# A change to a kernel

A Trainium2 kernel in raw Bass. Each change is traced through the code before it is run; then its result is given, and at the end why.

## The inputs

From the reference program:

~~~python
kernel_name = 'mk_prb_d1_jaxref_r8_79b53e'
~~~

The reference program's inputs, by name, type and shape:

~~~text
L0_attn_x: float32 [8, 256, 128]
L0_attn_norm_g: float32 [128]
L0_attn_norm_b: float32 [128]
L0_attn_Wq: float32 [128, 1024]
L0_attn_Wkv: float32 [128, 2048]
L0_attn_q_scale: float32 [64]
L0_attn_k_scale: float32 [64]
L0_attn_null_kv: float32 [16, 4, 64]
L0_attn_Wout: float32 [1024, 128]
L0_ffn_sg_w: float32 [256, 128]
L0_ffn_su_w: float32 [256, 128]
L0_ffn_sd_w: float32 [128, 256]
L0_ffn_router_w: float32 [8, 128]
L0_ffn_routing_bias: float32 [8]
L0_ffn_wg: float32 [8, 256, 128]
L0_ffn_wu: float32 [8, 256, 128]
L0_ffn_wd: float32 [8, 128, 256]
~~~

## The kernel

This version passes the check below. Parts that the changes do not touch are left out, as marked.

~~~python
from contextlib import ExitStack
import concourse.bass as bass
from concourse import mybir
F32 = mybir.dt.float32
F32R = mybir.dt.float32r
BF16 = mybir.dt.bfloat16
I32 = mybir.dt.int32
U32 = mybir.dt.uint32
ALU = mybir.AluOpType
ACT = mybir.ActivationFunctionType
AX = mybir.AxisListType
P = 128
BATCH, SEQ, DIM = 8, 256, 128
HEADS, DH, NNULL = 16, 64, 2
INNER = HEADS * DH
E, I, TOPK = 8, 256, 2
NT = BATCH * SEQ // P
TB = SEQ // P
PAIRS = HEADS // 2
K0 = NNULL + P
K1 = NNULL + SEQ
KS = K0 + K1
SIM_SCALE = 8.0
LN_EPS = 1e-5
L2_EPS2 = 1e-24
MASKED = -1e30
SLOPES = [2.0 ** (-0.5 * (h + 1)) for h in range(HEADS)]
MU = 8
SLOT_TILES = -(-(NT * TOPK + E - 1) // MU) * MU
SLOTS = SLOT_TILES * P
DRAIN = 9
TURNS = SLOT_TILES // MU
RX, RY, RH = 8, 4, 4
def build(nc, a, out):
    with ExitStack() as ctx:
        def sb(name, shape, dt=F32):
            return ctx.enter_context(nc.sbuf_tensor(name, shape, dt))
        def sem(name):
            return ctx.enter_context(nc.semaphore(name))
        bank = [ctx.enter_context(nc.psum_tensor(f"bank{i}", [P, 512], F32)) for i in range(8)]
        xg_dram = nc.dram_tensor("slot_x", [SLOTS, DIM], F32).ap()
        yg_dram = nc.dram_tensor("slot_y", [SLOTS, DIM], F32).ap()
        xn1T = sb("xn1T", [P, NT * P])
        xn2T = sb("xn2T", [P, NT * P])
# ... lines 45 to 55 left out
        kdim = sb("kdim", [P, 1])
# ... lines 57 to 60 left out
        mhalf = sb("mhalf", [P, 64])
        rslope = sb("rslope", [P, HEADS])
# ... lines 63 to 66 left out
        kT = arena_a[:, 0:HEADS * K1].rearrange("p (h k) -> p h k", k=K1)
        v = arena_a[:, HEADS * K1:HEADS * K1 + TB * INNER].rearrange("p (t d) -> p t d", d=INNER)
        qT = arena_a[:, HEADS * K1 + TB * INNER:HEADS * K1 + TB * INNER + PAIRS * SEQ].rearrange("p (c q) -> p c q", q=SEQ)
        arena_b = sb("arena_b", [P, 11008])
        at = [0]
        def carve(n):
            at[0] += n
            return arena_b[:, at[0] - n:at[0]]
# ... lines 75 to 87 left out
        ktok = [carve(INNER) for _ in range(2)]
        qtok = [carve(INNER) for _ in range(2)]
        sqb = [carve(512) for _ in range(2)]
        sim = [carve(KS) for _ in range(2)]
        prob = carve(4 * KS).rearrange("p (h k) -> p h k", k=KS)
        th = carve(I)
        hs = carve(2 * I).rearrange("p (c q) -> p c q", q=SEQ)
        yT = carve(SEQ)
        xres = carve(TB * DIM).rearrange("p (t d) -> p t d", d=DIM)
        yg = carve(TB * TOPK * DIM).rearrange("p (t c d) -> p t c d", c=TOPK, d=DIM)
        z0, z1, z2 = (carve(TB * DIM).rearrange("p (t d) -> p t d", d=DIM) for _ in range(3))
        assert at[0] <= 11008
        probT = [sb(f"probT{i}", [P, 3 * P]) for i in range(2)]
        arena_r = sb("arena_r", [P, 3072], F32R)
        rt = [0]
        def carve_r(n):
            rt[0] += n
            return arena_r[:, rt[0] - n:rt[0]]
        mxT, mhT = ([[carve_r(n), carve_r(n)] for _ in range(r)] for n, r in ((P, RH), (I, 2)))
        rt[0] = 0
        xs1, xs2 = ([carve_r(SEQ), carve_r(SEQ)] for _ in range(2))
# ... lines 109 to 111 left out
        pnT = sb("pnT", [96, SEQ], F32R)
# ... lines 113 to 116 left out
        ssq, ssm, rpow, rnorm = ([sb(f"{n}{i}", [P, HEADS // 2]) for i in range(2)] for n in ("ssq", "ssm", "rpow", "rnorm"))
        xs_late = [sb(f"xs_late{i}", [P, SEQ], F32R) for i in range(2)]
        slot_now = sb("slot_now", [P, TB, TOPK], I32)
        w_now = sb("w_now", [P, TB, TOPK])
# ... lines 121 to 124 left out
        def three_d(n, m):
            at[0] += n * m
            return scratch[:, at[0] - n * m:at[0]].rearrange("p (n m) -> p n m", m=m)
# ... lines 128 to 154 left out
        S = {n: sem(n) for n in [
# ... lines 156 to 170 left out
        filled = [sem(f"side{i}_filled") for i in range(2)]
        left = [sem(f"side{i}_left") for i in range(2)]
        m_out = [sem(f"m_out{r}") for r in range(RY)]
        def bc(ap, n):
            return ap.unsqueeze(2).to_broadcast([ap.shape[0], ap.shape[1], n])
        def front(ap, n):
            return ap.unsqueeze(1).to_broadcast([ap.shape[0], n, ap.shape[1]])
        def staged(first, drain, steps, lag):
            return {st: st - lag for st in steps if (not first or st >= lag) and (not drain or st < lag)}
        side = [bank[5], bank[7]]
        JOBS = [[(0, "next", "kq", 0, 1, 0), (2, "next", "kq", 0, 1, 1), (4, "next", "kq", 0, 0, 0), (6, "next", "kq", 0, 0, 1),
                 (8, "next", "kq", 1, 1, 0), (10, "next", "kq", 1, 1, 1), (12, "next", "kq", 1, 0, 0), (14, "next", "kq", 1, 0, 1)],
                [(0, "own", "tr", 1, 1, 0), (1, "own", "tr", 1, 1, 1), (2, "own", "tr", 1, 0, 0), (3, "prev", "pn", 0, 0, 0),
# ... lines 184 to 186 left out
        PARTS = {"ahead": ("next",), "first": ("next", "own"), "mid": ("next", "own", "prev"),
                 "last": ("own", "prev"), "drain": ("prev",)}
        def jobs(part, b, s, banks=(1, 0)):
            found = []
            for i in banks:
                def count(of_part, until=HEADS):
                    return sum(1 for job in JOBS[i] if job[0] < until and job[1] in PARTS[of_part])
                for at_step, whose, kind, c, w, t in JOBS[i]:
                    if at_step != s or whose not in PARTS[part]:
                        continue
                    n = count(part, s)
                    if part != "ahead":
                        n = n + count("ahead")
                        if part != "first":
                            n = n + count("first") - count("mid")
                            if part == "drain":
                                n = n + count("last") - count("mid")
                            n = b * count("mid") + n
                    found.append((kind, c, w, t, i, n))
            return found
        def nth(c, w, t):
            return 4 * c + 2 * (1 - w) + t
        def head_at(part, s, lag):
            h = s - lag
            return h if (("own" if h >= 0 else "prev") in PARTS[part] and part != "ahead") else None
# ... lines 212 to 218 left out
        EARLY = 4
        def settled(eng):
            eng.sem_inc(g.passed, 1)
# ... lines 222 to 268 left out
        def _(pool):
# ... lines 270 to 301 left out
            pool.wait_ge(g.n_sm, 1)
            gp.tensor_tensor(nr[:], nsm[:], mhalf[0:32, 0:1], ALU.pow).then_inc(g.n_r, 1)
            pool.wait_ge(g.slots_ready, 1)
            pool.wait_ge(g.zero_in, 16 * (SLOT_TILES * DIM // 1280))
            for k in range(NT):
                for c in range(TOPK):
                    pool.indirect_dma_start(xg_dram, bass.IndirectOffsetOnAxis(ap=slot[:, k, c:c + 1], axis=0),
                                            xn1[:, k, :], None).then_inc(g.scattered, 16)
            pool.wait_ge(g.scattered, 16 * NT * TOPK)
            pool.wait_ge(g.t_ev, 8)
            gp.memset(arena_a[:, 0:HEADS * K1], 0.0).then_inc(g.kt_zero, 1)
            for r in range(RY):
                pool.wait_ge(m_out[r], 16 * (SLOT_TILES // RY))
            def entry(part, b):
                whose = PARTS[part]
                for s in range(HEADS if part != "drain" else DRAIN):
                    h = head_at(part, s, 2)
                    if h is not None:
                        pool.wait_ge(g.rd, HEADS * b + h + 1)
                        settled(pool)
                        pr = prob[:, h % 4, K0:KS]
                        gp.tensor_scalar(pr, pr, rden[:, h % HEADS, 1:2], None, ALU.mult).then_inc(g.pn1, 1)
                    if h is not None and h % 2:
                        p = h // 2
                        pool.wait_ge(g.pn0, HEADS * b + h + 1)
                        pool.wait_ge(g.pn1, HEADS * b + h + 1)
                        if p == 0 and part != "first":
                            pool.wait_ge(g.pn_hi, 2 * b)
                        settled(pool)
                        q = p % PAIRS
                        two = prob[:, h % 4 - 1:h % 4 + 1, :]
                        for t, c0 in ((0, 0), (1, K0)):
                            gp.tensor_copy(pnull[:, t, 4 * q:4 * q + 4].rearrange("p (h n) -> p h n", n=2),
                                           two[:, :, c0:c0 + NNULL]).then_inc(g.pnc, 1)
                    for kind, c, w, t, i, n in jobs(part, b, s):
                        if kind == "kq":
                            j = nth(c, w, t)
                            nb = b + 1
                            pool.wait_ge(g.ssm_ready, 8 * nb + j + 1)
                            if w == 0:
                                gp.tensor_tensor(rnorm[j % 2][:], ssm[j % 2][:], mhalf[:, 0:HEADS // 2],
                                                 ALU.pow).then_inc(g.r_ready, 1)
                            else:
                                gp.tensor_tensor(rpow[j % 2][:], ssm[j % 2][:], mhalf[:, 0:HEADS // 2],
                                                 ALU.pow).then_inc(g.pw, 1)
                                pool.wait_ge(g.pw, 4 * nb + 2 * c + t + 1)
                                gp.tensor_tensor(rnorm[j % 2][:], rpow[j % 2][:], rslope[:, c * 8:c * 8 + 8],
                                                 ALU.mult).then_inc(g.r_ready, 1)
                    if s == 10 and "own" in whose:
                        pool.wait_ge(g.fin, b + 1)
                        settled(pool)
                        gp.tensor_copy(slot_now[:], slot[:, bass.ds(b * TB, TB), :]).then_inc(g.now, 1)
                        gp.tensor_copy(w_now[:], wts[:, bass.ds(b * TB, TB), :]).then_inc(g.now, 1)
                        pool.wait_ge(g.now, 2 * b + 2)
                        settled(pool)
                        for t in range(TB):
                            for c in range(TOPK):
                                pool.indirect_dma_start(yg[:, t, c, :], None, yg_dram,
                                                        bass.IndirectOffsetOnAxis(ap=slot_now[:, t, c:c + 1], axis=0)
                                                        ).then_inc(g.gath, 16)
            entry("ahead", -1)
            entry("first", 0)
# ... lines 364 to 368 left out
        def _(act):
# ... lines 370 to 377 left out
            def split_group(n):
                srcs, dst, _ = groups[n]
                w = len(srcs) * P
                act.wait_ge(g.w_ps, n + 1)
                sc.activation(dst[0], bank[n % EARLY][:, 0:w], ACT.Copy).then_inc(g.w_hi, 1)
# ... lines 383 to 453 left out
            for half in range(2):
                r = slice(half * DH, half * DH + DH)
                sc.activation(kT[r, half:HEADS:2, 0:NNULL],
                              nkT[r, :].rearrange("p (q c) -> p q c", c=4)[:, :, 2 * half:2 * half + 2],
                              ACT.Copy).then_inc(g.kt_null, 1)
            for r in range(RY):
                act.wait_ge(m_out[r], 16 * (SLOT_TILES // RY))
            def entry(part, b):
                whose = PARTS[part]
                nb = b + 1
                for s in range(HEADS if part != "drain" else DRAIN):
                    if s == 0 and "next" in whose:
                        for xT, xs in ((xn2T, xs2), (xn1T, xs1)):
                            sc.activation(xs[0], xT[:, bass.ds(nb * SEQ, SEQ)], ACT.Copy).then_inc(g.xhi, 1)
                    h = head_at(part, s, 5)
                    if h is not None and h % 2:
                        p = h // 2
                        act.wait_ge(g.pvd, PAIRS * b + p + 1)
                        if part != "first" or p >= 2:
                            act.wait_ge(g.oread, PAIRS * b + p - 1)
                        sc.activation(oT[p % 2][0], opair, ACT.Copy).then_inc(g.ohi, 1)
                    h = head_at(part, s, 1)
                    if h is not None:
                        if part != "first" or h >= 4:
                            act.wait_ge(g.ptps, HEADS * b + h - 3)
                            act.wait_ge(g.pnc, 2 * (PAIRS * b + h // 2 - 1))
                        act.wait_ge(g.ttr, TB * (HEADS * b + h + 1))
                        for t, c in ((0, slice(0, K0)), (1, slice(K0, KS))):
                            sc.activation(prob[:, h % 4, c], sim[h % 2][:, c], ACT.Exp, scale=-1.0,
# ... lines 483 to 485 left out
                    if h is not None and h % 2 == 0:
                        act.wait_ge(g.ptps, HEADS * b + h + 1)
                        if part != "first" or h >= 2:
                            act.wait_ge(g.pvd, PAIRS * b + h // 2)
                        sc.activation(probT[0][:], bank[2][:, 0:3 * P], ACT.Copy).then_inc(g.ptev_a, 1)
                    for kind, c, w, t, i, n in jobs(part, b, s):
                        if kind != "yt":
                            act.wait_ge(filled[i], n + 1)
                        if kind == "kq":
                            j = nth(c, w, t)
                            if part != "ahead" or j >= 2:
                                act.wait_ge(g.kqn, 8 * nb + j - 1)
                            sc.activation(sqb[j % 2], side[i][:], ACT.Square).then_inc(g.ksq, 1)
                        if kind == "tr":
                            if c == 0 and part != "ahead":
                                act.wait_ge(g.sps, HEADS * b + HEADS // 2)
                            if c == 1 and part != "first":
                                act.wait_ge(g.sps, HEADS * b)
                            tt = slice(t * P, (t + 1) * P)
                            if w == 0:
                                for half in range(2):
                                    r = slice(half * DH, half * DH + DH)
                                    ins = sc.activation(kT[r, 8 * c + half:8 * c + 8:2, NNULL + t * P:NNULL + (t + 1) * P],
                                                        side[i][r, :].rearrange("p (q k) -> p q k", k=P), ACT.Copy,
                                                        scale=kdim[r, 0:1])
                            else:
                                ins = sc.activation(qT[:, 4 * c:4 * c + 4, tt],
                                                    side[i][:].rearrange("p (q k) -> p q k", k=P), ACT.Copy)
                            ins.then_inc(g.kq_ev, 1)
                            act.wait_ge(g.kq_ev, 8 * (nb if c == 0 else b) + nth(c, w, t) + 1)
                            act.sem_inc(left[i], 1)
                        if kind == "v":
                            if c == 0 and part != "ahead":
                                act.wait_ge(g.pvd, PAIRS * b + PAIRS // 2)
                            if c == 1 and part != "first":
                                act.wait_ge(g.pvd, PAIRS * b)
                            sc.activation(v[:, t, c * 512:(c + 1) * 512], side[i][:], ACT.Copy).then_inc(g.vev, 1)
                            act.wait_ge(g.vev, 4 * (nb if c == 0 else b) + 2 * c + t + 1)
                            act.sem_inc(left[i], 1)
                        if kind == "sh":
                            if part != "first" or c:
                                act.wait_ge(g.sh_h, 2 * b + c)
                            sc.activation(th, side[i][:, 0:SEQ], ACT.Tanh, scale=0.5).then_inc(g.sh_th, 1)
                        if kind == "pn":
                            for r in (0, 64):
                                sc.activation(pnT[r:r + 32, :], side[i][0:32, 0:SEQ], ACT.Copy).then_inc(g.pn_hi, 1)
                    if s == 6 and "prev" in whose:
                        act.wait_ge(g.oread, PAIRS * b)
                        act.wait_ge(g.fin, b)
                        sc.activation(yT, bank[6][:, 0:SEQ], ACT.Copy).then_inc(g.yev, 1)
                    if s in (10, 11) and "own" in whose:
                        c = s - 10
                        act.wait_ge(g.sh_h, 2 * b + c + 1)
                        if part != "first":
                            act.wait_ge(g.shd, b)
                        sc.activation(hss[0][:, c * SEQ:(c + 1) * SEQ], hs[:, c, :], ACT.Copy).then_inc(g.sh_hi, 1)
                    if s == 3 and "own" in whose:
                        sc.activation(xs_late[0][:], xn1T[:, bass.ds(b * SEQ, SEQ)], ACT.Copy).then_inc(g.late_hi, 1)
# ... lines 544 to 550 left out
        def _(dve):
            ve = nc.vector
            chain = [0]
            def link(ins):
                chain[0] += 1
                ins.then_inc(g.chain, 1)
                dve.wait_ge(g.chain, chain[0])
            def split_group(n):
                srcs, dst, _ = groups[n]
                w = len(srcs) * P
                dve.wait_ge(g.w_hi, n + 1)
                ve.tensor_tensor(dst[1], bank[n % EARLY][:, 0:w], dst[0].bitcast(F32), ALU.subtract).then_inc(g.w_lo, 1)
# ... lines 563 to 636 left out
            def turn(it, first, drain, steps=range(MU)):
                xs, hs, mid = (staged(first, drain, steps, lag) for lag in (0, 4, 2))
                for st in steps:
# ... lines 640 to 653 left out
                    if st in mid:
# ... lines 655 to 663 left out
                        ve.scalar_tensor_tensor(out=mh[j % RH], in0=mga[j % 2], scalar=0.5, in1=ps[:, I:2 * I],
                                                op0=ALU.mult, op1=ALU.mult).then_inc(g.m_h, 1)
            turn(0, True, False)
            with dve.Fori(1, TURNS) as it:
# ... lines 668 to 673 left out
            def entry(part, b):
                whose = PARTS[part]
                nb = b + 1
                for s in range(HEADS if part != "drain" else DRAIN):
                    if s == 0 and "next" in whose:
                        for i, (xT, xs) in enumerate(((xn2T, xs2), (xn1T, xs1))):
                            dve.wait_ge(g.xhi, 2 * nb + i + 1)
                            ve.tensor_tensor(xs[1], xT[:, bass.ds(nb * SEQ, SEQ)], xs[0].bitcast(F32),
                                             ALU.subtract).then_inc(g.xlo, 1)
                    h = head_at(part, s, 0)
                    if h is not None:
                        dve.wait_ge(g.sps, HEADS * b + h + 1)
                        if part != "first" or h >= 2:
                            dve.wait_ge(g.exp, TB * (HEADS * b + h - 1))
                        settled(dve)
                        for t, c in ((0, slice(0, K0)), (1, slice(K0, KS))):
# ... lines 690 to 699 left out
                    if h is not None:
                        dve.wait_ge(g.exp, TB * (HEADS * b + h + 1))
                        ve.reciprocal(rden[:, h % HEADS, :], den[:, h % HEADS, :]).then_inc(g.rd, 1)
                        dve.wait_ge(g.rd, HEADS * b + h + 1)
                        pr0 = prob[:, h % 4, 0:K0]
                        ve.tensor_scalar(pr0, pr0, rden[:, h % HEADS, 0:1], None, ALU.mult).then_inc(g.pn0, 1)
                    h = head_at(part, s, 3)
                    if h is not None and h % 2:
                        dve.wait_ge(g.ptps, HEADS * b + h + 1)
                        if part != "first" or h >= 2:
                            dve.wait_ge(g.pvd, PAIRS * b + h // 2)
                        ve.tensor_copy(probT[1][:], bank[3][:, 0:3 * P]).then_inc(g.ptev_d, 1)
                    for kind, c, w, t, i, n in jobs(part, b, s - 1):
                        if kind == "kq":
                            j = nth(c, w, t)
                            dve.wait_ge(g.r_ready, 8 * nb + j + 1)
                            if part != "ahead":
                                dve.wait_ge(g.kq_ev, 8 * b + j + 1)
                            dst = (qtok if w else ktok)[t][:, c * 512:(c + 1) * 512]
                            ve.tensor_tensor(dst.rearrange("p (h d) -> p h d", d=DH),
                                             side[i][:].rearrange("p (h d) -> p h d", d=DH), bc(rnorm[j % 2][:], DH),
                                             ALU.mult).then_inc(g.kqn, 1)
                            dve.wait_ge(g.kqn, 8 * nb + j + 1)
                            dve.sem_inc(left[i], 1)
                        if kind == "sh":
                            dve.wait_ge(g.sh_th, 2 * b + c + 1)
                            ve.scalar_tensor_tensor(out=th, in0=th, scalar=1.0, in1=side[i][:, 0:SEQ],
                                                    op0=ALU.add, op1=ALU.mult).then_inc(g.sh_a, 1)
                            dve.wait_ge(g.sh_a, 2 * b + c + 1)
                            ve.scalar_tensor_tensor(out=hs[:, c, :], in0=th, scalar=0.5, in1=side[i][:, SEQ:2 * SEQ],
                                                    op0=ALU.mult, op1=ALU.mult).then_inc(g.sh_h, 1)
                            dve.wait_ge(g.sh_h, 2 * b + c + 1)
                            dve.sem_inc(left[i], 1)
                        if kind == "pn":
                            dve.wait_ge(g.pn_hi, 2 * b)
                            ve.tensor_tensor(pnT[32:64, :], side[i][0:32, 0:SEQ], pnT[0:32, :].bitcast(F32),
                                             ALU.subtract).then_inc(g.pn_lo, 1)
                            dve.wait_ge(g.pn_lo, b)
                            dve.sem_inc(left[i], 1)
                        if kind == "yt":
                            dve.wait_ge(filled[i], n + 1)
                            dve.wait_ge(g.res_in, 16 * b)
                            dve.wait_ge(g.gath, 16 * TB * TOPK * b)
                            dve.wait_ge(g.stored, 16 * b)
                            ve.tensor_tensor(z0, side[i][:, 0:SEQ].rearrange("p (t d) -> p t d", d=DIM), xres,
                                             ALU.add).then_inc(g.zc, 1)
                            for k, (src, dst) in enumerate(((z0, z1), (z1, z2))):
                                dve.wait_ge(g.zc, 2 * b - 1 + k)
                                if k == 0:
                                    dve.sem_inc(left[i], 1)
                                for tt in range(TB):
                                    ins = ve.scalar_tensor_tensor(out=dst[:, tt, :], in0=yg[:, tt, k, :],
                                                                  scalar=w_now[:, tt, k:k + 1], in1=src[:, tt, :],
                                                                  op0=ALU.mult, op1=ALU.add)
                                ins.then_inc(g.zc if k == 0 else g.fin, 1)
                    for kind, c, w, t, i, n in jobs(part, b, s):
                        if kind == "kq":
                            j = nth(c, w, t)
                            dve.wait_ge(g.ksq, 8 * nb + j + 1)
                            ve.reduce_sum(ssq[j % 2][:], sqb[j % 2].rearrange("p (h d) -> p h d", d=DH), AX.X).then_inc(g.red, 1)
                            dve.wait_ge(g.red, 8 * nb + j + 1)
                            ve.tensor_scalar(ssm[j % 2][:], ssq[j % 2][:], L2_EPS2, None, ALU.max).then_inc(g.ssm_ready, 1)
                    if s in (10, 11) and "own" in whose:
                        c = s - 10
                        dve.wait_ge(g.sh_hi, 2 * b + c + 1)
                        ve.tensor_tensor(hss[1][:, c * SEQ:(c + 1) * SEQ], hs[:, c, :],
                                         hss[0][:, c * SEQ:(c + 1) * SEQ].bitcast(F32), ALU.subtract).then_inc(g.sh_lo, 1)
                    if s == 3 and "own" in whose:
                        dve.wait_ge(g.late_hi, b + 1)
                        ve.tensor_tensor(xs_late[1][:], xn1T[:, bass.ds(b * SEQ, SEQ)], xs_late[0][:].bitcast(F32),
                                         ALU.subtract).then_inc(g.late_lo, 1)
            entry("ahead", -1)
            entry("first", 0)
# ... lines 773 to 779 left out
            def three(dst, lhs, rhs, first, last):
                te.matmul(dst, lhs[0], rhs[0], start=first, stop=False)
                te.matmul(dst, lhs[1], rhs[0], start=False, stop=False)
                return te.matmul(dst, lhs[0], rhs[1], start=False, stop=last)
            def transpose_group(n):
                srcs, _, _ = groups[n]
                if n == 0:
                    pe.wait_ge(g.gu_in, 32)
                if n == E:
                    pe.wait_ge(g.d_in, 64)
                if n >= EARLY:
                    pe.wait_ge(g.w_lo, n - EARLY + 1)
                for i, src in enumerate(srcs):
                    ins = te.transpose(bank[n % EARLY][:, i * P:(i + 1) * P], src, ident[:])
                ins.then_inc(g.w_ps, 1)
# ... lines 795 to 831 left out
            def expert_of(n):
                return pe.value_load(tile_expert[0:1, bass.ds(n, 1)], min_val=0, max_val=E - 1)
# ... lines 834 to 923 left out
            def entry(part, b):
                whose = PARTS[part]
                for s in range(HEADS if part != "drain" else DRAIN):
                    todo = jobs(part, b, s)
                    h = head_at(part, s, 0)
                    if h is not None:
                        if h % 8 == 0:
                            pe.wait_ge(g.kq_ev, 8 * b + 4 + h // 2)
                        if part != "first" or h >= 2:
                            pe.wait_ge(g.ttr, TB * (HEADS * b + h - 1))
                        te.matmul(bank[h % 2][:, 0:K0], qT[:, h // 2, 0:P], kT[:, h, 0:K0], start=True, stop=True)
                        te.matmul(bank[h % 2][:, K0:KS], qT[:, h // 2, P:SEQ], kT[:, h, :], start=True, stop=True).then_inc(g.sps, 1)
                    h = head_at(part, s, 4)
                    if h is not None and h % 2:
                        p = h // 2
                        if p == 0 or p == 4:
                            pe.wait_ge(g.vev, 4 * b + 2 + p // 2)
                        if part != "first" or p >= 1:
                            pe.wait_ge(g.olo, PAIRS * b + p)
                        for half, evacuated in ((0, g.ptev_a), (1, g.ptev_d)):
                            pe.wait_ge(evacuated, PAIRS * b + p + 1)
                            r, hh = slice(half * DH, (half + 1) * DH), 2 * (p % PAIRS) + half
                            te.matmul(opair[r, 0:SEQ], v[:, 0, hh * DH:(hh + 1) * DH], probT[half][:, 0:SEQ], start=True, stop=False)
                            ins = te.matmul(opair[r, P:SEQ], v[:, 1, hh * DH:(hh + 1) * DH], probT[half][:, SEQ:3 * P],
                                            start=False, stop=True)
                        ins.then_inc(g.pvd, 1)
                    h = head_at(part, s, 3)
                    if h is not None:
                        pe.wait_ge(g.pn0, HEADS * b + h + 1)
                        pe.wait_ge(g.pn1, HEADS * b + h + 1)
                        if part != "first" or h >= 2:
                            pe.wait_ge(g.ptev_d if h % 2 else g.ptev_a, PAIRS * b + h // 2)
                        for k, c in enumerate((NNULL, K0 + NNULL, K0 + NNULL + P)):
                            ins = te.transpose(bank[2 + h % 2][:, k * P:(k + 1) * P], prob[:, h % 4, c:c + P], ident[:])
                        ins.then_inc(g.ptps, 1)
                    for job in todo:
                        side_job(job, b)
                    if s == 5 and "prev" in whose:
                        pe.wait_ge(g.pn_lo, b)
                        te.matmul(bank[6][:, 0:SEQ], unull[:], pnT[:], start=False, stop=False)
                    h = head_at(part, s, 6)
                    if h is not None and h % 2:
                        p = h // 2
                        if p == 0 and part != "first":
                            pe.wait_ge(g.yev, b)
                        pe.wait_ge(g.olo, PAIRS * b + p + 1)
                        three(bank[6][:, 0:SEQ], [x[:, p % PAIRS, :] for x in wo], oT[p % 2], p == 0,
                              p == -1).then_inc(g.oread, 1)
                    if s == 12 and "own" in whose:
                        pe.wait_ge(g.sh_lo, 2 * b + 2)
                        for c in range(2):
                            ins = three(bank[6][:, 0:SEQ], [x[:, c, :] for x in sd], [x[:, c * SEQ:(c + 1) * SEQ] for x in hss],
                                        False, False)
                        ins.then_inc(g.shd, 1)
# ... lines 978 to 983 left out
_INS = ['L0_attn_x', 'L0_attn_norm_g', 'L0_attn_norm_b', 'L0_attn_Wq', 'L0_attn_Wkv', 'L0_attn_q_scale',
        'L0_attn_k_scale', 'L0_attn_null_kv', 'L0_attn_Wout', 'L0_ffn_sg_w', 'L0_ffn_su_w', 'L0_ffn_sd_w',
        'L0_ffn_router_w', 'L0_ffn_routing_bias', 'L0_ffn_wg', 'L0_ffn_wu', 'L0_ffn_wd']
def kernel(**inputs):
# ... lines 988 to 993 left out
    for name in _INS:
        a = _np.ascontiguousarray(inputs[name])
        arrays[f"in_{name}_dram"] = a
        args[name] = nc.dram_tensor(f"in_{name}_dram", a.shape, _mybir.dt.from_np(a.dtype), kind="ExternalInput").ap()
    out = nc.dram_tensor("out_0_dram", inputs['L0_attn_x'].shape, _mybir.dt.float32, kind="ExternalOutput").ap()
# ... lines 999 to 1002 left out
~~~

## The check

Each version is built for the chip and then run in the instruction-level simulator with its race detector on. The run must end, and the outputs must be finite and agree with the reference within bounds. A version can fail by a data race, a semaphore race, a deadlock, NaN or inf, wrong values, a read of memory that it has not written, or a refusal by the build. The simulator fills memory that was never written with NaN and refuses most reads of bytes that still belong to an earlier tile.

## Change 1, to the kernel above

~~~diff
--- before.py
+++ after.py
@@ -180,12 +180,16 @@
         side = [bank[5], bank[7]]
         JOBS = [[(0, "next", "kq", 0, 1, 0), (2, "next", "kq", 0, 1, 1), (4, "next", "kq", 0, 0, 0), (6, "next", "kq", 0, 0, 1),
                  (8, "next", "kq", 1, 1, 0), (10, "next", "kq", 1, 1, 1), (12, "next", "kq", 1, 0, 0), (14, "next", "kq", 1, 0, 1)],
-                [(0, "own", "tr", 1, 1, 0), (1, "own", "tr", 1, 1, 1), (2, "own", "tr", 1, 0, 0), (3, "prev", "pn", 0, 0, 0),
+                [(0, "own", "tr", 1, 1, 0), (1, "own", "tr", 1, 1, 1), (2, "prev", "pn", 0, 0, 0), (3, "own", "tr", 1, 0, 0),
                  (4, "own", "tr", 1, 0, 1), (5, "own", "v", 1, 0, 0), (6, "own", "v", 1, 0, 1), (7, "prev", "yt", 0, 0, 0),
                  (8, "own", "sh", 0, 0, 0), (9, "own", "sh", 1, 0, 0), (10, "next", "tr", 0, 1, 0), (11, "next", "tr", 0, 1, 1),
                  (12, "next", "tr", 0, 0, 0), (13, "next", "tr", 0, 0, 1), (14, "next", "v", 0, 0, 0), (15, "next", "v", 0, 0, 1)]]
         PARTS = {"ahead": ("next",), "first": ("next", "own"), "mid": ("next", "own", "prev"),
                  "last": ("own", "prev"), "drain": ("prev",)}
+        def behind(part, b, s, lag):
+            if s < lag:
+                part, b, s = {"ahead": None, "first": "ahead", "mid": "mid", "last": "mid", "drain": "last"}[part], b - 1, s + HEADS
+            return [(part, b, job) for job in jobs(part, b, s - lag)] if part else []
         def jobs(part, b, s, banks=(1, 0)):
             found = []
             for i in banks:
@@ -312,6 +316,21 @@
             gp.memset(arena_a[:, 0:HEADS * K1], 0.0).then_inc(g.kt_zero, 1)
             for r in range(RY):
                 pool.wait_ge(m_out[r], 16 * (SLOT_TILES // RY))
+            def norms(b, job):
+                kind, c, w, t, i, n = job
+                if kind == "kq":
+                    j = nth(c, w, t)
+                    nb = b + 1
+                    pool.wait_ge(g.ssm_ready, 8 * nb + j + 1)
+                    if w == 0:
+                        gp.tensor_tensor(rnorm[j % 2][:], ssm[j % 2][:], mhalf[:, 0:HEADS // 2],
+                                         ALU.pow).then_inc(g.r_ready, 1)
+                    else:
+                        gp.tensor_tensor(rpow[j % 2][:], ssm[j % 2][:], mhalf[:, 0:HEADS // 2],
+                                         ALU.pow).then_inc(g.pw, 1)
+                        pool.wait_ge(g.pw, 4 * nb + 2 * c + t + 1)
+                        gp.tensor_tensor(rnorm[j % 2][:], rpow[j % 2][:], rslope[:, c * 8:c * 8 + 8],
+                                         ALU.mult).then_inc(g.r_ready, 1)
             def entry(part, b):
                 whose = PARTS[part]
                 for s in range(HEADS if part != "drain" else DRAIN):
@@ -333,20 +352,8 @@
                         for t, c0 in ((0, 0), (1, K0)):
                             gp.tensor_copy(pnull[:, t, 4 * q:4 * q + 4].rearrange("p (h n) -> p h n", n=2),
                                            two[:, :, c0:c0 + NNULL]).then_inc(g.pnc, 1)
-                    for kind, c, w, t, i, n in jobs(part, b, s):
-                        if kind == "kq":
-                            j = nth(c, w, t)
-                            nb = b + 1
-                            pool.wait_ge(g.ssm_ready, 8 * nb + j + 1)
-                            if w == 0:
-                                gp.tensor_tensor(rnorm[j % 2][:], ssm[j % 2][:], mhalf[:, 0:HEADS // 2],
-                                                 ALU.pow).then_inc(g.r_ready, 1)
-                            else:
-                                gp.tensor_tensor(rpow[j % 2][:], ssm[j % 2][:], mhalf[:, 0:HEADS // 2],
-                                                 ALU.pow).then_inc(g.pw, 1)
-                                pool.wait_ge(g.pw, 4 * nb + 2 * c + t + 1)
-                                gp.tensor_tensor(rnorm[j % 2][:], rpow[j % 2][:], rslope[:, c * 8:c * 8 + 8],
-                                                 ALU.mult).then_inc(g.r_ready, 1)
+                    for job_part, job_b, job in behind(part, b, s, 1):
+                        norms(job_b, job)
                     if s == 10 and "own" in whose:
                         pool.wait_ge(g.fin, b + 1)
                         settled(pool)
@@ -458,6 +465,49 @@
                               ACT.Copy).then_inc(g.kt_null, 1)
             for r in range(RY):
                 act.wait_ge(m_out[r], 16 * (SLOT_TILES // RY))
+            def side_out(part, b, job):
+                kind, c, w, t, i, n = job
+                nb = b + 1
+                if kind != "yt":
+                    act.wait_ge(filled[i], n + 1)
+                if kind == "kq":
+                    j = nth(c, w, t)
+                    if part != "ahead" or j >= 2:
+                        act.wait_ge(g.kqn, 8 * nb + j - 1)
+                    sc.activation(sqb[j % 2], side[i][:], ACT.Square).then_inc(g.ksq, 1)
+                if kind == "tr":
+                    if c == 0 and part != "ahead":
+                        act.wait_ge(g.sps, HEADS * b + HEADS // 2)
+                    if c == 1 and part != "first":
+                        act.wait_ge(g.sps, HEADS * b)
+                    tt = slice(t * P, (t + 1) * P)
+                    if w == 0:
+                        for half in range(2):
+                            r = slice(half * DH, half * DH + DH)
+                            ins = sc.activation(kT[r, 8 * c + half:8 * c + 8:2, NNULL + t * P:NNULL + (t + 1) * P],
+                                                side[i][r, :].rearrange("p (q k) -> p q k", k=P), ACT.Copy,
+                                                scale=kdim[r, 0:1])
+                    else:
+                        ins = sc.activation(qT[:, 4 * c:4 * c + 4, tt],
+                                            side[i][:].rearrange("p (q k) -> p q k", k=P), ACT.Copy)
+                    ins.then_inc(g.kq_ev, 1)
+                    act.wait_ge(g.kq_ev, 8 * (nb if c == 0 else b) + nth(c, w, t) + 1)
+                    act.sem_inc(left[i], 1)
+                if kind == "v":
+                    if c == 0 and part != "ahead":
+                        act.wait_ge(g.pvd, PAIRS * b + PAIRS // 2)
+                    if c == 1 and part != "first":
+                        act.wait_ge(g.pvd, PAIRS * b)
+                    sc.activation(v[:, t, c * 512:(c + 1) * 512], side[i][:], ACT.Copy).then_inc(g.vev, 1)
+                    act.wait_ge(g.vev, 4 * (nb if c == 0 else b) + 2 * c + t + 1)
+                    act.sem_inc(left[i], 1)
+                if kind == "sh":
+                    if part != "first" or c:
+                        act.wait_ge(g.sh_h, 2 * b + c)
+                    sc.activation(th, side[i][:, 0:SEQ], ACT.Tanh, scale=0.5).then_inc(g.sh_th, 1)
+                if kind == "pn":
+                    for r in (0, 64):
+                        sc.activation(pnT[r:r + 32, :], side[i][0:32, 0:SEQ], ACT.Copy).then_inc(g.pn_hi, 1)
             def entry(part, b):
                 whose = PARTS[part]
                 nb = b + 1
@@ -488,47 +538,8 @@
                         if part != "first" or h >= 2:
                             act.wait_ge(g.pvd, PAIRS * b + h // 2)
                         sc.activation(probT[0][:], bank[2][:, 0:3 * P], ACT.Copy).then_inc(g.ptev_a, 1)
-                    for kind, c, w, t, i, n in jobs(part, b, s):
-                        if kind != "yt":
-                            act.wait_ge(filled[i], n + 1)
-                        if kind == "kq":
-                            j = nth(c, w, t)
-                            if part != "ahead" or j >= 2:
-                                act.wait_ge(g.kqn, 8 * nb + j - 1)
-                            sc.activation(sqb[j % 2], side[i][:], ACT.Square).then_inc(g.ksq, 1)
-                        if kind == "tr":
-                            if c == 0 and part != "ahead":
-                                act.wait_ge(g.sps, HEADS * b + HEADS // 2)
-                            if c == 1 and part != "first":
-                                act.wait_ge(g.sps, HEADS * b)
-                            tt = slice(t * P, (t + 1) * P)
-                            if w == 0:
-                                for half in range(2):
-                                    r = slice(half * DH, half * DH + DH)
-                                    ins = sc.activation(kT[r, 8 * c + half:8 * c + 8:2, NNULL + t * P:NNULL + (t + 1) * P],
-                                                        side[i][r, :].rearrange("p (q k) -> p q k", k=P), ACT.Copy,
-                                                        scale=kdim[r, 0:1])
-                            else:
-                                ins = sc.activation(qT[:, 4 * c:4 * c + 4, tt],
-                                                    side[i][:].rearrange("p (q k) -> p q k", k=P), ACT.Copy)
-                            ins.then_inc(g.kq_ev, 1)
-                            act.wait_ge(g.kq_ev, 8 * (nb if c == 0 else b) + nth(c, w, t) + 1)
-                            act.sem_inc(left[i], 1)
-                        if kind == "v":
-                            if c == 0 and part != "ahead":
-                                act.wait_ge(g.pvd, PAIRS * b + PAIRS // 2)
-                            if c == 1 and part != "first":
-                                act.wait_ge(g.pvd, PAIRS * b)
-                            sc.activation(v[:, t, c * 512:(c + 1) * 512], side[i][:], ACT.Copy).then_inc(g.vev, 1)
-                            act.wait_ge(g.vev, 4 * (nb if c == 0 else b) + 2 * c + t + 1)
-                            act.sem_inc(left[i], 1)
-                        if kind == "sh":
-                            if part != "first" or c:
-                                act.wait_ge(g.sh_h, 2 * b + c)
-                            sc.activation(th, side[i][:, 0:SEQ], ACT.Tanh, scale=0.5).then_inc(g.sh_th, 1)
-                        if kind == "pn":
-                            for r in (0, 64):
-                                sc.activation(pnT[r:r + 32, :], side[i][0:32, 0:SEQ], ACT.Copy).then_inc(g.pn_hi, 1)
+                    for job in behind(part, b, s, 1):
+                        side_out(*job)
                     if s == 6 and "prev" in whose:
                         act.wait_ge(g.oread, PAIRS * b)
                         act.wait_ge(g.fin, b)
@@ -671,6 +682,60 @@
             dve.sem_inc(g.stored, 16)
             for r in range(RY):
                 dve.wait_ge(m_out[r], 16 * (SLOT_TILES // RY))
+            def scale_by_norm(part, b, job):
+                kind, c, w, t, i, n = job
+                nb = b + 1
+                if kind == "kq":
+                    j = nth(c, w, t)
+                    dve.wait_ge(g.r_ready, 8 * nb + j + 1)
+                    if part != "ahead":
+                        dve.wait_ge(g.kq_ev, 8 * b + j + 1)
+                    dst = (qtok if w else ktok)[t][:, c * 512:(c + 1) * 512]
+                    ve.tensor_tensor(dst.rearrange("p (h d) -> p h d", d=DH),
+                                     side[i][:].rearrange("p (h d) -> p h d", d=DH), bc(rnorm[j % 2][:], DH),
+                                     ALU.mult).then_inc(g.kqn, 1)
+                    dve.wait_ge(g.kqn, 8 * nb + j + 1)
+                    dve.sem_inc(left[i], 1)
+            def side_out(part, b, job):
+                kind, c, w, t, i, n = job
+                nb = b + 1
+                if kind == "sh":
+                    dve.wait_ge(g.sh_th, 2 * b + c + 1)
+                    ve.scalar_tensor_tensor(out=th, in0=th, scalar=1.0, in1=side[i][:, 0:SEQ],
+                                            op0=ALU.add, op1=ALU.mult).then_inc(g.sh_a, 1)
+                    dve.wait_ge(g.sh_a, 2 * b + c + 1)
+                    ve.scalar_tensor_tensor(out=hs[:, c, :], in0=th, scalar=0.5, in1=side[i][:, SEQ:2 * SEQ],
+                                            op0=ALU.mult, op1=ALU.mult).then_inc(g.sh_h, 1)
+                    dve.wait_ge(g.sh_h, 2 * b + c + 1)
+                    dve.sem_inc(left[i], 1)
+                if kind == "pn":
+                    dve.wait_ge(g.pn_hi, 2 * b)
+                    ve.tensor_tensor(pnT[32:64, :], side[i][0:32, 0:SEQ], pnT[0:32, :].bitcast(F32),
+                                     ALU.subtract).then_inc(g.pn_lo, 1)
+                    dve.wait_ge(g.pn_lo, b)
+                    dve.sem_inc(left[i], 1)
+                if kind == "yt":
+                    dve.wait_ge(filled[i], n + 1)
+                    dve.wait_ge(g.res_in, 16 * b)
+                    dve.wait_ge(g.gath, 16 * TB * TOPK * b)
+                    dve.wait_ge(g.stored, 16 * b)
+                    ve.tensor_tensor(z0, side[i][:, 0:SEQ].rearrange("p (t d) -> p t d", d=DIM), xres,
+                                     ALU.add).then_inc(g.zc, 1)
+                    for k, (src, dst) in enumerate(((z0, z1), (z1, z2))):
+                        dve.wait_ge(g.zc, 2 * b - 1 + k)
+                        if k == 0:
+                            dve.sem_inc(left[i], 1)
+                        for tt in range(TB):
+                            ins = ve.scalar_tensor_tensor(out=dst[:, tt, :], in0=yg[:, tt, k, :],
+                                                          scalar=w_now[:, tt, k:k + 1], in1=src[:, tt, :],
+                                                          op0=ALU.mult, op1=ALU.add)
+                        ins.then_inc(g.zc if k == 0 else g.fin, 1)
+                if kind == "kq":
+                    j = nth(c, w, t)
+                    dve.wait_ge(g.ksq, 8 * nb + j + 1)
+                    ve.reduce_sum(ssq[j % 2][:], sqb[j % 2].rearrange("p (h d) -> p h d", d=DH), AX.X).then_inc(g.red, 1)
+                    dve.wait_ge(g.red, 8 * nb + j + 1)
+                    ve.tensor_scalar(ssm[j % 2][:], ssq[j % 2][:], L2_EPS2, None, ALU.max).then_inc(g.ssm_ready, 1)
             def entry(part, b):
                 whose = PARTS[part]
                 nb = b + 1
@@ -709,56 +774,10 @@
                         if part != "first" or h >= 2:
                             dve.wait_ge(g.pvd, PAIRS * b + h // 2)
                         ve.tensor_copy(probT[1][:], bank[3][:, 0:3 * P]).then_inc(g.ptev_d, 1)
-                    for kind, c, w, t, i, n in jobs(part, b, s - 1):
-                        if kind == "kq":
-                            j = nth(c, w, t)
-                            dve.wait_ge(g.r_ready, 8 * nb + j + 1)
-                            if part != "ahead":
-                                dve.wait_ge(g.kq_ev, 8 * b + j + 1)
-                            dst = (qtok if w else ktok)[t][:, c * 512:(c + 1) * 512]
-                            ve.tensor_tensor(dst.rearrange("p (h d) -> p h d", d=DH),
-                                             side[i][:].rearrange("p (h d) -> p h d", d=DH), bc(rnorm[j % 2][:], DH),
-                                             ALU.mult).then_inc(g.kqn, 1)
-                            dve.wait_ge(g.kqn, 8 * nb + j + 1)
-                            dve.sem_inc(left[i], 1)
-                        if kind == "sh":
-                            dve.wait_ge(g.sh_th, 2 * b + c + 1)
-                            ve.scalar_tensor_tensor(out=th, in0=th, scalar=1.0, in1=side[i][:, 0:SEQ],
-                                                    op0=ALU.add, op1=ALU.mult).then_inc(g.sh_a, 1)
-                            dve.wait_ge(g.sh_a, 2 * b + c + 1)
-                            ve.scalar_tensor_tensor(out=hs[:, c, :], in0=th, scalar=0.5, in1=side[i][:, SEQ:2 * SEQ],
-                                                    op0=ALU.mult, op1=ALU.mult).then_inc(g.sh_h, 1)
-                            dve.wait_ge(g.sh_h, 2 * b + c + 1)
-                            dve.sem_inc(left[i], 1)
-                        if kind == "pn":
-                            dve.wait_ge(g.pn_hi, 2 * b)
-                            ve.tensor_tensor(pnT[32:64, :], side[i][0:32, 0:SEQ], pnT[0:32, :].bitcast(F32),
-                                             ALU.subtract).then_inc(g.pn_lo, 1)
-                            dve.wait_ge(g.pn_lo, b)
-                            dve.sem_inc(left[i], 1)
-                        if kind == "yt":
-                            dve.wait_ge(filled[i], n + 1)
-                            dve.wait_ge(g.res_in, 16 * b)
-                            dve.wait_ge(g.gath, 16 * TB * TOPK * b)
-                            dve.wait_ge(g.stored, 16 * b)
-                            ve.tensor_tensor(z0, side[i][:, 0:SEQ].rearrange("p (t d) -> p t d", d=DIM), xres,
-                                             ALU.add).then_inc(g.zc, 1)
-                            for k, (src, dst) in enumerate(((z0, z1), (z1, z2))):
-                                dve.wait_ge(g.zc, 2 * b - 1 + k)
-                                if k == 0:
-                                    dve.sem_inc(left[i], 1)
-                                for tt in range(TB):
-                                    ins = ve.scalar_tensor_tensor(out=dst[:, tt, :], in0=yg[:, tt, k, :],
-                                                                  scalar=w_now[:, tt, k:k + 1], in1=src[:, tt, :],
-                                                                  op0=ALU.mult, op1=ALU.add)
-                                ins.then_inc(g.zc if k == 0 else g.fin, 1)
-                    for kind, c, w, t, i, n in jobs(part, b, s):
-                        if kind == "kq":
-                            j = nth(c, w, t)
-                            dve.wait_ge(g.ksq, 8 * nb + j + 1)
-                            ve.reduce_sum(ssq[j % 2][:], sqb[j % 2].rearrange("p (h d) -> p h d", d=DH), AX.X).then_inc(g.red, 1)
-                            dve.wait_ge(g.red, 8 * nb + j + 1)
-                            ve.tensor_scalar(ssm[j % 2][:], ssq[j % 2][:], L2_EPS2, None, ALU.max).then_inc(g.ssm_ready, 1)
+                    for job in behind(part, b, s, 2):
+                        scale_by_norm(*job)
+                    for job in behind(part, b, s, 1):
+                        side_out(*job)
                     if s in (10, 11) and "own" in whose:
                         c = s - 10
                         dve.wait_ge(g.sh_hi, 2 * b + c + 1)
~~~

### Trace

1. The diff, in order.
 - JOBS: bank[7]'s "pn" moves from step 3 to step 2, and "tr" (c=1, w=0, t=0) from step 2 to step 3.
 - New helper `behind(part, b, s, lag)`: returns jobs from `lag` steps earlier, crossing entry boundaries.
 - Pool: the `rnorm`/`rpow` work becomes `norms`, at lag 1 instead of 0 (g.ssm_ready, g.pw, g.r_ready).
 - ACT: side-bank work becomes `side_out`, at lag 1 instead of 0 (filled, left, g.ksq, g.kq_ev, g.vev, g.sh_th, g.pn_hi; qT, kT, v, th, pnT).
 - DVE: kq scaling goes from lag 1 to lag 2. The kq reduction goes from lag 0 to lag 1. "sh", "pn" and "yt" stay at lag 1 but pass through `behind`.

2. Does `behind` return the right jobs and counts at a boundary? In "first", s=0, lag 1 it gives ("ahead", -1, step 15). In "first", s=1, lag 2 the step is 17-2=15. The first "mid" entry (b=1) names ("mid", 0) although its predecessor was "first".
 - `jobs("mid", 0, 15)` gives n = count(mid,15) + ahead + first - mid. "mid" has two more bank[7] jobs than "first" (pn and yt), both before step 14, so this equals count(first,15) + ahead.
 - Steps 14 and 15 hold only "next" jobs, and their branches test `part != "ahead"` (the same for "first" and "mid").
 - For "drain" it looks in "last", which has no "next" jobs. "ahead" yields none. The indices are right.

3. Does the drain still finish everything? DRAIN = 9, so s runs 0 to 8. "yt" is at 7, and DVE handles it at s=8. "pn" is at 2, handled at s=3. All complete.

4. Does the moved "pn" find its data? The last pair's `pnull` copy is h=15 on Pool at lag 2, so next entry's s=1. PE's job is at s=2. Pool's next overwrite, p=0 at s=3, waits `g.pn_hi, 2 * b`. ACT issues both copies at its s=3, after its wait for filled[1]. DVE's `g.pn_lo` follows at s=3, and PE asks for it at s=5. No cycle is seen; side_job's own waits are left out.

5. Does the one-step delay deadlock bank[5]? Take j=1, job step 2: PE fills at 2; ACT squares, DVE reduces and Pool normalises at 3; DVE scales at 4 and raises left[0]. PE's next fill, at its own step 4, comes after the score matmuls and transposes of that step. DVE's step-4 waits before `scale_by_norm` ask for sps and ptps from those earlier PE instructions. At the end, j=7 fills at 14 and is scaled at next s=0, before the next j=0 needs bank[5]. No cycle.

6. Are the pair buffers safe? For sqb, ACT waits `g.kqn, 8 * nb + j - 1`, which says job j-2 was scaled, hence reduced. On DVE at an even step, `scale_by_norm` for j precedes the reduction for j+1, and Pool cannot write rnorm for j+2 before ssm_ready for j+2, later still. These close.

7. Later waits: ACT hss at s=10 wants sh_h 2b+1, given by DVE at s=9; at s=11 it wants 2b+2, from DVE at s=10 after ACT's Tanh of the same step. vev for p=0 (4b+2) is wanted by PE at s=5, and ACT gives it at s=0. kq_ev 8b+4 is wanted at s=0, and ACT gives it at the previous s=14. Satisfiable.

8. What else did ACT's old lag-0 `act.wait_ge(filled[i], n + 1)` protect? Besides the read of the bank, it told ACT that PE had finished the job, including its reads of SBUF operands. At s=0 ACT executes
 `sc.activation(xs[0], xT[:, bass.ds(nb * SEQ, SEQ)], ACT.Copy).then_inc(g.xhi, 1)`
 for xs2 and xs1, with no wait in front. These are single sets of buffers (hi and lo), overwritten each entry. The only possible guard is an earlier wait on ACT.

9. Who reads xs late in an entry? "next" jobs project the next batch: kq at 14, v at 14 and at 15. Only xs1/xs2 hold the split of batch nb; xs_late holds xn1T of batch b, for "own" work. side_job's operands are in left-out lines, but the printed allocation leaves xs1/xs2 as the only split next-batch projection inputs, and xs_late's xn1T points to xs1 for v.

10. Old order, "ahead" then "first": ACT at s=15 waits filled[1] for v(15), then writes xs for batch 1. PE's reads were complete. The kq job at 14 was covered in the same way.

11. New order: at "ahead" s=15 ACT handles only step-14 jobs. It waits for their filled, copies v(14), and raises left[1]. PE needs that left to reuse bank[7], so v(15) starts no earlier than then. ACT's next instructions, at "first" s=0, write xs2[0] and xs1[0] from `xn2T`/`xn1T` columns 256 to 511. The wait for filled of v(15) comes below, in `behind(part, b, s, 1)` of that same s=0, after the writes.

12. Does another wait order it? In "ahead", `head_at` is None, so ACT has no attention waits. In a middle entry (b=3) at s=15, h=14 waits ttr 16*3+15=63 and ptps for an earlier head; h=12 waits ptps 61, which PE raises before its step-15 side job. None covers v(15). PE waits cannot hold ACT back. DVE's write of xs[1] waits only `g.xhi, 2 * nb + i + 1`. Its reduction of kq(14) covers ksq, and `scale_by_norm` for it comes below the xs write at s=0. So xs1[1] is exposed as well.

13. Step 11 is not merely a chance overlap: the left[1] increment releases PE's v(15), and ACT then goes on to overwrite its input without waiting for v(15) to finish. The engines run independently; as the Trainium skill's architecture page says, unsynchronised access to the same memory by two engines is a hazard. The pair has no happens-before path in the printed lines. The same happens at each "mid" start.

14. Ranking: counts, drain, bank reuse and pair buffers hold, and no cycle was found. The unordered SBUF pair, PE's read of xs1 in v(15) against ACT's copy (and DVE's subtract) at the next s=0, is met at the first boundary, before outputs can be compared. The forecast is a data race. The residual doubt is side_job's unseen operand choice and the left-out tail of ACT's `entry`.

Verdict before the run: it fails with a data race (chance of passing: 7 in 100).

### Result

The version failed with a data race.

~~~text
RaceCondition: Single-core race (core 0)
WRITE(arena_r) without proper synchronization with prior op READ(arena_r) which is PE instruction #641, but this WRITE is only synchronized with PE instructions through #638.
Prior Instruction I-4683 :  PE Matmult out=[dt.float32@bank7_set:[[512, 128], [1, 512]]] in=[dt.float32r@wkv_lo_set+1024:[[2048, 128], [1, 512]], dt.float32r@arena_r_set+128:[[3072, 128], [1, 128]]] start_tensor_calc=False stop_tensor_calc=True tile_size=(128, 128) tile_position=(0, 0)  update:S[side1_filled]++1
Current Instruction I-1262 : ACT Activation out=[dt.float32r@arena_r_set:[[3072, 128], [1, 256]]] in=[dt.float32@xn1T_set+256:[[2048, 128], [1, 256]], 0, 1, 0] func=ActivationFunctionType.Copy  update:S[xhi]++1
~~~

## Trying a fix

Step 11 found this. The WRITE, I-1262 with update xhi, is ACT's `xs[0]` copy of `xn1T` from column 256; the READ, PE #641 into bank7 with update side1_filled, is v(15) of "ahead". ACT is ordered only after PE #638.

~~~diff
--- before.py
+++ after.py
@@ -514,4 +514,6 @@
                 for s in range(HEADS if part != "drain" else DRAIN):
                     if s == 0 and "next" in whose:
+                        for _, _, job in behind(part, b, s, 1):
+                            act.wait_ge(filled[job[4]], job[5] + 1)
                         for xT, xs in ((xn2T, xs2), (xn1T, xs1)):
                             sc.activation(xs[0], xT[:, bass.ds(nb * SEQ, SEQ)], ACT.Copy).then_inc(g.xhi, 1)
~~~

Before both copies ACT now waits for v(15)'s `filled[1]` count; kq(14) was waited for at s=15. DVE's `xs[1]` write follows through `g.xhi`. "ahead" yields no job, and "mid" uses the count that `side_out` uses. PE's step 15 needs ACT only through its own s=15, so no cycle is likely. The counts of the other shifted jobs close when recounted; left-out lines or a race hidden behind this one remain the risk. Chance of passing: 86 in 100.

The patched version passed the check.

The pass confirms that the added waits, on v(15)'s count at "first" and "mid" starts, closed the race without a deadlock; no chip ran the patched version. This cures the fault. `xs[1]` is covered through `g.xhi`, so no other printed place needs mending. The wait also holds the `xs2` copy and ACT's following s=0 work until v(15) ends, giving up that overlap; kq and v operands rest partly on left-out lines.

## Why change 1 failed

What protected the copies before change 1 was program order on ACT: at s=15 it passed `act.wait_ge(filled[i], n + 1)` for v(15), and only then reached the next entry's s=0.

The deciding rule, from the Trainium skill's architecture overview, is that engines run independently and unsynchronised access to the same memory is a real hazard. A chip could multiply batch 1 values into batch 0's v (not run).

The trace in hindsight. The forecast was right. Steps 8 to 11 decided it, naming the copy, the v(15) read and the wait now below it. One number is false: step 12's "h=14 waits ttr 16*3+15=63". The code waits `TB * (HEADS * b + h + 1)`, which is 2 * 63 = 126; the conclusion stands. Step 9 inferred side_job's operands from left-out lines; the message supports `xs1[0]` as v's operand. No run showed the exposure of `xs1[1]` to DVE's subtract or the repeat at each "mid" start on its own; the patched version orders both. Its pass supports the no-cycle findings of steps 4, 5 and 7.

To carry over. When an engine's evacuation work is delayed by a step, list what its completion wait also protected, such as overwriting the producer's input buffers at the next entry, and check that each such write is still ordered after the reads it could disturb, by that wait or by another.
